# A change to a kernel

A Trainium2 kernel in raw Bass. Each change is traced through the code before it is run; then its result is given, and at the end why.

## The kernel

This version passes the check below. Parts that the changes do not touch are left out, as marked.

~~~python
from contextlib import ExitStack
import numpy as np
import concourse.bass as bass
from concourse import mybir
F32 = mybir.dt.float32
BF16 = mybir.dt.bfloat16
F16 = mybir.dt.float16
I32 = mybir.dt.int32
U32 = mybir.dt.uint32
ALU = mybir.AluOpType
ACT = mybir.ActivationFunctionType
AX = mybir.AxisListType.X
P = 128
B, L, D = 4, 256, 128
NT = B * L // P
H, DK = 16, 8
TOP = 5
PH, NK = 8, 32
KT8 = 8
NE = NK * NK
EH = NE // P
# ... lines 22 to 27 left out
VW = H * (DK + 1) + 24
HW = 32
# ... lines 30 to 116 left out
VC, VSN, VS, VCN = range(4)
def program(nc, a, out):
    with ExitStack() as ctx:
        def sb(name, shape, dt=F32):
            return ctx.enter_context(nc.sbuf_tensor(name, shape, dt))
        sems = {}
        def sem(name):
            if name not in sems:
                sems[name] = ctx.enter_context(nc.semaphore(name))
            return sems[name]
        ps = ctx.enter_context(nc.psum_tensor("ps", [P, 8, 512], F32))
        def bank16(n, k=1):
            return ps[:, n:n + k, :].rearrange("p a c -> p (a c)").bitcast(BF16)
        Gb, Xb, HDb = sb("Gb", [P, EH * NT * P]), sb("Xb", [P, 4096]), sb("HDb", [P, EH * 2 * P])
        Sb, simb = sb("Sb", [P, 5888]), sb("simb", [P, NT * 512])
        Glow, Ghigh = Gb[:, 0:EH * NT * P // 2], Gb[:, EH * NT * P // 2:]
        KTb, xnb, ctxTb = sb("KTb", [P, H // 4 * NT * P]), sb("xnb", [P, NT * D]), sb("ctxTb", [P, NT * P])
        taken = {}
        def over(base, shape):
            n, at = int(np.prod(shape[1:])), taken.get(id(base), 0)
            taken[id(base)] = at + n
            w = base[:, at:at + n]
            if len(shape) == 3:
                return w.rearrange("p (a c) -> p a c", a=shape[1])
            if len(shape) == 4:
                return w.rearrange("p (a c d) -> p a c d", a=shape[1], c=shape[2])
            return w
        ld = {}
        for name, ap in a.items():
# ... lines 146 to 151 stand in the diff
            elif name in ("w_q", "w_qT"):
                ld[name] = over(simb, shape)
            elif name == "keysT":
                ld[name] = over(Ghigh, shape)
            elif name in ("dft", "idft", "ctx", "wkv0T", "wq0T", "wo0T"):
                ld[name] = over(Glow, shape)
            else:
                ld[name] = sb("sb_" + name, shape, ap.dtype)
        ident, ones, cur = ld["ident"], ld["ones"], ld["x"]
        tg = sb("tg", [P, 6])
# ... lines 162 to 167 stand in the diff
        spec = over(Xb, [P, 2, B * P])
        cps = over(Glow, [P, 2, B * H])
        corr = over(Glow, [P, L])
        ew = over(Glow, [P, L])
        sm = sb("sm", [P, 64])
# ... lines 173 to 190 stand in the diff
        tix = sb("tix", [P, 2, 16, 8], U32)
        tixf = sb("tixf", [P, 2, 16, 8])
        cand = sb("cand", [P, 2, PH, CAND])
# ... lines 194 to 219 left out
        KT = KTb[:, :].rearrange("p (j t) -> p j t", j=4)
        QT = Sb[:, 4096:5120].rearrange("p (j t) -> p j t", j=4)
        oT = Sb[:, 0:1024].rearrange("p (g t) -> p g t", g=4)
        V = sb("V", [P, NT, VW])
        ra = Sb[:, 5120:5376].rearrange("p (t d) -> p t d", t=2)
        rb = Sb[:, 5376:5632].rearrange("p (t d) -> p t d", t=2)
        mx = sb("mx", [P, 2, H])
        probs = sb("probs", [P, 2, 4, 512])
        rcp = sb("rcp", [P, 2 * H])
# ... lines 229 to 236 left out
        rt = sb("rt", [P, 8, 16])
        cmp = ctxTb[:, 768:1024].rearrange("p (a t e f) -> p a t e f", a=2, t=2, e=8)
        gu = [Sb[0:IP, 1024:1536], Xb[0:IP, 2816:3328], Xb[0:IP, 3328:3840]]
# ... lines 240 to 250 stand in the diff
        ]
        def loaded(eng, g):
            eng.wait_ge(sem(f"load{g}"), 16 * len(groups[g]))
        @block.sync
        def _(sp):
            for g, names in enumerate(groups):
                for n in names:
                    if n == "dn":
                        sp.wait_ge(sem("G_psum"), 2 * EH)
# ... lines 260 to 265 stand in the diff
                if t % 2 == 0:
                    sp.wait_ge(sem("x4_ready"), t // 2 + 1)
                sp.dma_start(out.rearrange("b (j p) d -> (b j) p d", p=P)[t], cur[:, t, :]).then_inc(sem("stored"), 16)
# ... lines 269 to 276 stand in the diff
                ins.then_inc(sem("pool_chain"), 1)
                n[0] += 1
                g.wait_ge(sem("pool_chain"), n[0])
            loaded(g, 2)
            def look_a(b, q):
                t = 2 * b + q
                g.wait_ge(sem("tix_ready"), t + 1)
                g.tensor_scalar(tixf[:, q, 0:8, :], tix[:, q, 0:8, :], float(NK), None, ALU.mult)
                link(g.tensor_copy(tixf[:, q, 8:16, :], tix[:, q, 8:16, :]))
                xi, yi = tixf[:, q, 0:8, :], tixf[:, q, 8:16, :]
                g.tensor_tensor(candi[:, q, :, 0:8], yi, xi[:, :, 0:1].broadcast_to([P, PH, 8]), ALU.add)
                g.tensor_tensor(candi[:, q, :, 8:12], yi[:, :, 0:4], xi[:, :, 1:2].broadcast_to([P, PH, 4]), ALU.add)
                g.tensor_tensor(candi[:, q, :, 12:16].rearrange("p h (a b) -> p h a b", a=2),
                                yi[:, :, 0:2].unsqueeze(2).broadcast_to([P, PH, 2, 2]),
                                xi[:, :, 2:4].unsqueeze(3).broadcast_to([P, PH, 2, 2]), ALU.add)
                i = g.tensor_tensor(candi[:, q, :, 16:20], xi[:, :, 4:8], yi[:, :, 0:1].broadcast_to([P, PH, 4]), ALU.add)
# ... lines 293 to 308 left out
            def look_d(b, q):
# ... lines 310 to 312 left out
                g.tensor_tensor(h4, h4, candi[:, q, :, :].unsqueeze(2).broadcast_to([P, PH, 8, CAND]),
# ... lines 314 to 324 left out
        def _(act):
            def copy(dst, src, s, scale=1.0):
                act.activation(dst, src, ACT.Copy, scale=scale).then_inc(sem(s), 1)
            loaded(act, 1)
# ... lines 329 to 390 stand in the diff
            for n in range(EH):
                gelu(n)
            soft(0, 0)
# ... lines 394 to 396 left out
            def onehots(b, _):
                act.wait_ge(sem("eT_psum"), b + 1)
                copy(elT[:, :, :].rearrange("p a c -> p (a c)"), ps[:, 3, 0:256], "elT_ready")
                copy(whl[:, 0, :], ps[:, 3, 256:384], "whi_ready", WSCALE)
            def turn_2(b, _):
                act.wait_ge(sem("xn2T_psum"), b + 1)
                copy(xn2T[:, :], ps[:, 4, 0:256], "xn2T_ready")
            def turn_q(b, _):
                act.wait_ge(sem("qT_psum"), b + 1)
                copy(QT[:, :, :].rearrange("p j c -> p (j c)"), ps[:, 6:8, :].rearrange("p a c -> p (a c)"), "QT_ready")
# ... lines 407 to 409 left out
            def prob(b, k):
# ... lines 411 to 414 left out
                act.activation(probs[:, g % 2, 2 * half:2 * half + 2, :], ps[:, 4 + 2 * half:6 + 2 * half, :], ACT.Exp,
                               scale=float(1.0 / np.sqrt(DK))).then_inc(sem("p_ready"), 1)
# ... lines 417 to 429 left out
            def route1(b, _):
                act.wait_ge(sem("ah_psum"), b + 1)
                act.activation(ah[0:AH, :], ps[0:AH, 7, 0:256], ACT.Gelu_apprx_tanh,
                               bias=ld["b1"][:, 0:1]).then_inc(sem("ah_ready"), 1)
            def route2(b, _):
                act.wait_ge(sem("rl_ready"), b + 1)
                act.activation(rt[:, 1, :], rt[:, 0, :], ACT.Exp).then_inc(sem("rexp_ready"), 1)
            def silu(b, n):
# ... lines 438 to 441 left out
                copy(gu[m % 3], ps[0:IP, m % 2, :], "gu_ready")
# ... lines 443 to 453 left out
        def _(v):
            n = [0]
            def link(ins):
# ... lines 457 to 466 stand in the diff
                rsqrt(rs, mv[:, 0:k, 1], k)
                for t in range(k):
                    i = v.tensor_scalar(dst[:, t, :], src[:, t, :], mv[:, t, 0:1], rs[:, 1, t:t + 1],
                                        ALU.subtract, ALU.mult)
                i.then_inc(sem(signal), 1)
            def norm_tiles(tiles):
                k = len(tiles)
                for t, (x, _, _) in enumerate(tiles):
                    i = v.bn_stats(st[:, t, :], x)
                link(i)
                for t in range(k):
                    i = v.bn_aggr(mv[:, t, :], st[:, t, :])
                link(i)
                x, y, u = rs[:, 0, 0:k], rs[:, 1, 0:k], rs[:, 2, 0:k]
                link(v.tensor_scalar(x, mv[:, 0:k, 1], EPS, None, ALU.add))
                link(v.tensor_scalar(u.bitcast(I32), x.bitcast(I32), 1, None, ALU.logical_shift_right))
                v.tensor_scalar(x, x, -0.5, None, ALU.mult)
                link(v.tensor_scalar(y.bitcast(I32), u.bitcast(I32), -1.0, float(0x5f3759df), ALU.mult, ALU.add))
# ... lines 485 to 490 left out
                for t, (src, dst, signal) in enumerate(tiles):
                    i = v.tensor_scalar(dst, src, mv[:, t, 0:1], rs[:, 1, t:t + 1], ALU.subtract, ALU.mult)
                    if t % 2:
                        i.then_inc(sem(signal), 1)
# ... lines 495 to 506 left out
            v.memset(qk[:, :, :, DK:DK + 1], 1.0).then_inc(sem("consts"), 1)
            v.wait_ge(sem("consts"), 1)
# ... lines 509 to 511 left out
            link(v.tensor_copy(posf[:, :], ld["pos"][:, :]))
# ... lines 513 to 517 left out
            for dst, turn, shift in ((A0, 0.25, TWO_PI / 4), (A1, 0.0, 0.0)):
# ... lines 519 to 524 left out
                link(v.scalar_tensor_tensor(dst, k, -C3, dst, ALU.mult, ALU.add))
                link(v.tensor_scalar(dst, dst, shift, None, ALU.add))
                i = v.tensor_scalar(dst, dst, 3.1415925, -3.1415925, ALU.min, ALU.max)
# ... lines 528 to 530 left out
            def rotate(src, c0, at, signal):
                k = len(src)
                for t in range(k):
                    s = src[t].rearrange("p (h a d) -> p h a d", h=H, a=2)
                    cc = cs[:, 0, c0 + t, :].unsqueeze(1).unsqueeze(1).broadcast_to([P, H, 2, 4])
                    ss = cs[:, 1, c0 + t, :].unsqueeze(1).unsqueeze(1).broadcast_to([P, H, 2, 4])
                    v.tensor_tensor(ra[:, t, :].rearrange("p (h a d) -> p h a d", h=H, a=2), s, cc, ALU.mult)
                    link(v.tensor_tensor(rb[:, t, :].rearrange("p (h a d) -> p h a d", h=H, a=2), s, ss, ALU.mult))
                a4, b4 = (w[:, 0:k, :].rearrange("p t (h a d) -> p t h a d", h=H, a=2) for w in (ra, rb))
                for t in range(k):
                    q = qk[:, at + t, :, 0:DK].rearrange("p h (a d) -> p h a d", a=2)
                    v.tensor_tensor(q[:, :, 0, :], a4[:, t, :, 0, :], b4[:, t, :, 1, :], ALU.subtract)
# ... lines 543 to 557 stand in the diff
                link(v.tensor_tensor(t1, x1, y1, ALU.mult))
                i = v.tensor_tensor(dst, t0, t1, op)
                if last:
                    i.then_inc(sem(last), 1)
                else:
                    link(i)
            cross(spec[:, 0, :], qf[:, 0, :], kv[:, KC, :], qf[:, 1, :], kv[:, KS, :], ALU.add)
            cross(spec[:, 1, :], qf[:, 1, :], kv[:, KCN, :], qf[:, 0, :], kv[:, KS, :], ALU.subtract)
# ... lines 566 to 581 stand in the diff
            def wide(x):
                return x.rearrange("p (c d) -> p c d", d=DK)
            t0, t1 = wide(tmp[:, 0:512]), wide(tmp[:, 512:1024])
# ... lines 585 to 621 stand in the diff
                    v.wait_ge(sem("shift_ready"), 1)
                v.tensor_tensor(sim[:, t, :], ps[:, t % 4, :], bshift[:, :], ALU.add).then_inc(sem("sim_ready"), 1)
            def best(b, q):
# ... lines 625 to 628 left out
                s3 = sim[:, t, :].rearrange("p (g k) -> p g k", k=NK)
# ... lines 630 to 632 left out
            def where(b, q):
                s3 = sim[:, 2 * b + q, :].rearrange("p (g k) -> p g k", k=NK)
# ... lines 635 to 637 left out
            def pair(b, q):
# ... lines 639 to 651 left out
                v.tensor_tensor(dd[:, q, :, :], sc[:, q, :, :], sc[:, q, :, 0:1].broadcast_to([P, PH, 8]),
                                ALU.subtract).then_inc(sem("dd_ready"), 1)
# ... lines 654 to 664 left out
            def weight(b, q):
# ... lines 666 to 669 left out
                v.tensor_reduce(eid[:, b % 2, q, :], hot[:, :, :], AX, ALU.add).then_inc(sem("hot_used"), 1)
# ... lines 671 to 675 left out
                v.tensor_tensor(wts[:, b % 2, q, :].rearrange("p (h k) -> p h k", h=PH), ex_[:, q, :, :],
                                zz[:, q, :].unsqueeze(2).broadcast_to([P, PH, 8]), ALU.mult).then_inc(sem("wts_ready"), 1)
# ... lines 678 to 686 left out
            def groups(b, _):
                v.wait_ge(sem("whi_ready"), b + 1)
                v.scalar_tensor_tensor(whl[:, 1, :], ps[:, 3, 256:384], WSCALE, whl[:, 0, :],
                                       ALU.mult, ALU.subtract).then_inc(sem("wlo_ready"), 1)
# ... lines 691 to 716 left out
            def weigh(b, c):
# ... lines 718 to 723 left out
                v.tensor_reduce(W[:, :, :].rearrange("p s c -> p (s c)"),
                                ps[:, 3, :].rearrange("p (c a) -> p c a", a=2), AX, ALU.add).then_inc(sem("W_taken"), 1)
# ... lines 726 to 757 left out
            def neg_max(b, _):
                v.wait_ge(sem("mx_ready"), b * 4 + 4)
                v.tensor_scalar(qk[:, :, :, DK], mx[:, :, :], -1.0, None, ALU.mult).then_inc(sem("mrep_ready"), 1)
            def attend(b, _):
# ... lines 762 to 764 left out
                v.tensor_tensor(att[:, :, :].rearrange("p t (h d) -> p (t h) d", h=H), o[:, :, 0:8],
                                rcp[:, :].unsqueeze(2).broadcast_to([P, 2 * H, DK]), ALU.mult).then_inc(sem("att_ready"), 1)
# ... lines 767 to 780 left out
                link(v.tensor_tensor(R[3][:, :, 0:MK], R[3][:, :, 0:MK], ld["io9"][:, :].unsqueeze(1).broadcast_to([P, 2, MK]), ALU.mult))
# ... lines 782 to 791 left out
                link(v.tensor_tensor(cmp[:, 1, :, :, :], cmp[:, 1, :, :, :], ld["tri"][:, :, :].unsqueeze(1).broadcast_to([P, 2, 8, 8]), ALU.mult))
# ... lines 793 to 814 left out
            def moe_out(b, _):
                x4 = cur[:, 2 * b:2 * b + 2, :]
                v.scalar_tensor_tensor(x4, macc[:, :, :], tg[:, 5:6], x4, ALU.mult, ALU.add).then_inc(sem("x4_ready"), 1)
# ... lines 818 to 834 left out
        @block.tensor
        def _(pe):
            def mm(o, l, r, start=True, stop=True):
# ... lines 838 to 844 stand in the diff
                for k in range(2):
# ... lines 846 to 963 stand in the diff
                elif 2 <= n < EH:
                    pe.wait_ge(sem("G_ready"), n - 1)
                elif n >= EH:
                    pe.wait_ge(sem("G_ready"), n - 3)
                mm(ps[:, G_BANK[n], :], ld["downT"][:, (n // 2) * P:(n // 2) * P + P],
                   xnT[:, (n % 2) * 512:(n % 2) * 512 + 512]).then_inc(sem("G_psum"), 1)
            def similar(t):
                if t >= 4:
                    pe.wait_ge(sem("sim_ready"), t - 3)
# ... lines 973 to 986 stand in the diff
                down_all(n)
            for t in range(4, NT):
                similar(t)
            for n in range(EH, 2 * EH):
                down_all(n)
            loaded(pe, 4)
            def onehots(b, _):
# ... lines 994 to 999 left out
                pe.transpose(ps[:, 3, 0:128], elh[:, 0, :], ident[:, :])
                pe.transpose(ps[:, 3, 128:256], elh[:, 1, :], ident[:, :])
                pe.transpose(ps[:, 3, 256:384], wts[:, b % 2, :, :].rearrange("p a c -> p (a c)"),
                             ident[:, :]).then_inc(sem("eT_psum"), 1)
            def token(b, c):
# ... lines 1005 to 1011 left out
                for t in range(TC):
                    i = mm(w[:, :, t, :], X[:, c % 2, :, t], Y[:, :, :, :, c * TC + t].rearrange("p q e k -> p q (e k)"))
                i.then_inc(sem("W_psum"), 1)
            def mix(b, _):
                pe.wait_ge(sem("HD_ready"), NC * b + NC)
                for t in range(2):
                    for e in range(EH):
                        i = mm(ps[:, 3, t * D:t * D + D], HD[:, e, t * P:t * P + P], ld["upl"][:, e, :], e == 0, e == EH - 1)
                i.then_inc(sem("y1_psum"), 1)
            def turn_2(b, _):
                pe.wait_ge(sem("xn2_ready"), b + 1)
                if b == 0:
                    pe.wait_ge(sem("kt_ready"), NT)
                    pe.wait_ge(sem("v_ready"), NT)
                else:
                    pe.wait_ge(sem("att_ready"), b)
                for t in range(2):
                    i = pe.transpose(ps[:, 4, t * P:t * P + P], xn2[:, t, :], ident[:, :])
                i.then_inc(sem("xn2T_psum"), 1)
            def query(b, _):
                pe.wait_ge(sem("xn2T_ready"), b + 1)
                for t in range(2):
                    o = ps[:, 4, 256 + t * P:256 + t * P + P]
                    mm(o, xn2T[:, t * P:t * P + P], ld["Wq1"][:, :], True, False)
                    i = bias(o, BQ1, 128)
                i.then_inc(sem("q1_psum"), 1)
            def turned(signal):
                for j in range(4):
                    for t in range(2):
                        o = (j % 2) * 256 + t * P
                        i = pe.transpose(ps[:, 6 + j // 2, o:o + P],
                                         qk[:, t, 4 * j:4 * j + 4, :].rearrange("p h w -> p (h w)"), ident[:, :])
                i.then_inc(sem(signal), 1)
# ... lines 1045 to 1049 left out
            def by_query(b, g):
# ... lines 1051 to 1054 left out
                for t in range(2):
                    for r in range(4):
                        row = slice(HW * r, HW * r + HW)
# ... lines 1058 to 1062 left out
            def score_(b, g):
# ... lines 1064 to 1068 left out
                for k in range(2):
                    for r in range(4):
                        row = slice(HW * r, HW * r + HW)
# ... lines 1072 to 1105 left out
            def route1(b, _):
# ... lines 1107 to 1111 left out
                mm(ps[0:AH, 7, 0:256], ld["w1T"][:, :], xn3T[b % 2]).then_inc(sem("ah_psum"), 1)
# ... lines 1113 to 1145 left out
def constants():
    t, f = np.arange(L)[:, None].astype(np.float64), np.arange(P)[None, :].astype(np.float64)
    w = 2 * np.pi / L
    nyq = np.where(np.arange(L) % 2 == 0, 1.0, -1.0)
    c, s = np.cos(w * ((t * f) % L)), np.sin(w * ((t * f) % L))
    sn, cn = s.copy(), c.copy()
    sn[:, 0], cn[:, 0] = nyq, nyq
    dft = np.stack([c, sn, s, cn], 1)
    ic, is_ = 2 * c.T / L, 2 * s.T / L
# ... lines 1155 to 1166 stand in the diff
    return {k: np.ascontiguousarray(v, dtype=np.float32) for k, v in r.items()}
def kernel(**inputs):
    import concourse.bacc as bacc
    from concourse.bass_utils import run_bass_kernel_spmd
    i = {k: np.asarray(v) for k, v in inputs.items()}
    def tiles(x):
        return x.reshape(NT, P, D).transpose(1, 0, 2)
    lay = {
        "x": tiles(i["x"]), "ctx": tiles(i["ctx_1024"]),
        "pos": np.concatenate([i["itok_BxS_0_4095"].reshape(NT, P).T, i["itok_BxS2_1_4095"].reshape(NT, P).T], 1),
# ... lines 1177 to 1184 stand in the diff
        "downT": i["L0_ffn_down_embed"].T, "upl": i["L0_ffn_up_embed"].reshape(EH, P, D).transpose(1, 0, 2),
        "Wq1": i["L1_xattn_W_q"], "Wkv1": i["L1_xattn_W_kv"], "Wo1": i["L1_xattn_W_o"],
        "rw": i["L1_ffn_router_w"].T, "w1T": i["L1_ffn_actor_w1"].T, "b1": i["L1_ffn_actor_b1"][:, None],
        "w2T": np.concatenate([i["L1_ffn_actor_w2"].T, i["L1_ffn_actor_b2"][None]], 0),
        "guT": np.stack([i["L1_ffn_gate_w"], i["L1_ffn_up_w"]], 1).transpose(3, 0, 1, 2),
        "dn": i["L1_ffn_down_w"].reshape(E8, D, IT, IP).transpose(3, 0, 2, 1).reshape(IP, E8 * IT, D),
# ... lines 1191 to 1194 left out
    for name, x in lay.items():
        x = np.ascontiguousarray(x)
        arrays["in_" + name] = x
        aps[name] = nc.dram_tensor("in_" + name, x.shape, mybir.dt.from_np(x.dtype), kind="ExternalInput").ap()
    out = nc.dram_tensor("out_0", (B, L, D), F32, kind="ExternalOutput").ap()
# ... lines 1200 to 1202 left out
~~~

## The check

Each version is built for the chip and then run in the instruction-level simulator with its race detector on. The run must end, and the outputs must be finite and agree with the reference within bounds. A version can fail by a data race, a semaphore race, a deadlock, NaN or inf, wrong values, a read of memory that it has not written, or a refusal by the build. The simulator fills memory that was never written with NaN and refuses most reads of bytes that still belong to an earlier tile.

## Change 1, to the kernel above

~~~diff
--- before.py
+++ after.py
@@ -146,6 +146,8 @@
             shape = list(ap.shape)
             if name == "gates":
                 shape = [P, 4]
+            if name == "bo":
+                continue
             if name == "dn":
                 dnb = sb("dnb", [P, E8 * IT * D])
                 ld[name] = dnb[0:IP, :].rearrange("p (a c) -> p a c", a=E8 * IT)
@@ -162,6 +164,7 @@
         cf = over(Xb, [P, B, 4 * P])
         ctxT = ctxTb
         kv = over(Sb, [P, 5, B * P])
+        dc = over(Sb, [P, 3, P])
         KC, KS, KCN, VVC, VVS = range(5)
         qf = over(Xb, [P, 2, B * P])
         tmp = over(Ghigh, [P, 2048])
@@ -173,18 +176,21 @@
         wcT = over(Glow, [P, 2, B * H])
         wf = over(Glow, [P, 3, B * H])
         aoT = HDb[:, 0:NT * P]
+        mneg = sm[:, 20:21]
         xnf = spec
         xn = xnb[:, :].rearrange("p (t d) -> p t d", t=NT)
         xnT = over(dnb, [P, NT * P])
         st = sb("st", [P, NT, 6])
         mv = sb("mv", [P, NT, 2])
         rs = sb("rs", [P, 4, NT])
-        xc = over(HDb, [P, NT, D])
+        over(HDb, [P, NT * P])
         xcT = over(HDb, [P, NT * P])
         cov = over(Ghigh, [P, D])
         var = sb("var", [P, 4, 16])
         keyS = over(Ghigh, [P, 16, NK])
         M = over(dnb, [P, 512])
+        bo = over(dnb, [P, D])
+        ld["bo"] = bo
         bshift = over(Ghigh, [P, 512])
         sim = simb[:, :].rearrange("p (t c) -> p t c", t=NT)
         top = sb("top", [P, 2, 16, 8])
@@ -240,11 +246,12 @@
         av = Sb[0:IP, 1536:3072].rearrange("p (a c) -> p a c", a=6)
         macc = xnb[:, 768:1024].rearrange("p (t d) -> p t d", t=2)
         assert all(v <= n for v, n in ((taken[id(Glow)], 4096), (taken[id(Ghigh)], 4096), (taken[id(Xb)], 4096), (taken[id(Sb)], 5888)))
+        CW_BANK = [0, 1, 4, 6]
         G_BANK = [6 + n % 2 if n < EH else 4 + n % 4 for n in range(2 * EH)]
         block = ctx.enter_context(nc.Block())
         groups = [
-            ["ctx", "dft"], ["x", "wkv0T", "wq0T", "rows", "ident", "ones", "lrow"],
-            ["idft", "wo0T", "gates", "gamma", "beta", "pos", "io20", "tri", "io9", "io16", "Wkv1"],
+            ["ctx", "dft"], ["x", "wkv0T", "wq0T", "rows", "ident", "ones"],
+            ["idft", "wo0T", "gates", "gamma", "beta", "pos", "bo", "io20", "tri", "io9", "io16", "Wkv1"],
             ["w_q", "w_qT", "keysT", "downT"],
             ["upl", "Wq1", "Wo1"],
             ["rw", "w1T", "b1", "w2T", "guT", "dn"],
@@ -260,6 +267,8 @@
                     src = a[n]
                     if n == "gates":
                         src = src.broadcast_to([P, 4])
+                    if n == "bo":
+                        src = src.broadcast_to([P, D])
                     idx = (slice(None),) * len(ld[n].shape)
                     sp.dma_start(ld[n][idx], src[idx]).then_inc(sem(f"load{g}"), 16)
             for t in range(NT):
@@ -269,8 +278,13 @@
             sp.wait_ge(sem("stored"), 16 * NT)
         @block.gpsimd
         def _(g):
+            g.memset(dc[:, :, :], 0.0).then_inc(sem("dc_clear"), 1)
             g.iota(iox[:, :, :], pattern=[[1, 16], [0, TC]], base=0, channel_multiplier=0,
                    allow_small_or_imprecise_dtypes=True).then_inc(sem("iox_ready"), 1)
+            loaded(g, 1)
+            g.wait_ge(sem("dc_clear"), 1)
+            g.tensor_scalar(dc[0:1, :, :].rearrange("p a c -> p (a c)"), ld["rows"][0:1, 0:384], float(L), None,
+                            ALU.mult).then_inc(sem("dc_ready"), 1)
             g.memset(Y[:, :, :, :, :], 0.0).then_inc(sem("Y_clear"), 1)
             n = [0]
             def link(ins):
@@ -329,62 +343,75 @@
             for b in range(B):
                 act.wait_ge(sem("cf_psum"), b + 1)
                 copy(cf[:, b, :], ps[:, b, :], "cf_ready")
-            act.wait_ge(sem("xnf_psum"), 1)
-            copy(xnf[:, :, :], ps[:, 4:6, :], "xnf_ready")
             loaded(act, 2)
             act.activation(tg[:, 0:4], ld["gates"][:, :], ACT.Tanh).then_inc(sem("tg_ready"), 1)
+            act.wait_ge(sem("kv_psum"), 4)
+            copy(kv[:, KS:KCN + 1, :], ps[:, 1:3, :], "kv_ready")
+            act.wait_ge(sem("kv_psum"), 5)
+            copy(kv[:, VVS, :], ps[:, 6, :], "kv_ready")
+            for k in range(2):
+                act.wait_ge(sem("xnf_psum"), k + 1)
+                copy(xnf[:, k, :], ps[:, 4 + k, :], "xnf_ready")
+            for k in range(2):
+                act.wait_ge(sem("ctxT_psum"), k + 1)
+                copy(ctxT[:, 512 * k:512 * k + 512], ps[:, 7 - k, :], "ctxT_ready")
+            act.wait_ge(sem("q_psum"), 2)
+            copy(qf[:, 1, :], ps[:, 5, :], "qf_ready")
             act.wait_ge(sem("ang_ready"), 1)
             act.activation(cs[:, :, :, :].rearrange("p a t f -> p (a t f)"),
                            ang[:, 0:2, :].rearrange("p a t -> p (a t)"), ACT.Sin).then_inc(sem("cs_ready"), 1)
-            act.wait_ge(sem("kv_psum"), 1)
-            copy(kv[:, 0:4, :], ps[:, 0:4, :], "kv_ready")
-            copy(kv[:, 4, :], ps[:, 6, :], "kv_ready")
-            for k in range(2):
-                act.wait_ge(sem("ctxT_psum"), k + 1)
-                copy(ctxT[:, 512 * k:512 * k + 512], ps[:, 7 * (1 - k), :], "ctxT_ready")
+            act.wait_ge(sem("tg_ready"), 1)
+            act.activation(sm[:, 62:63], tg[:, 0:1], ACT.Exp)
+            def ctx_values(k):
+                act.wait_ge(sem("v_psum"), 2 * k + 2)
+                act.activation(V[:, 2 * k:2 * k + 2, 0:9 * H].rearrange("p t (h d) -> p t h d", h=H)[:, :, :, 0:DK],
+                               ps[:, k, :].rearrange("p (t a h d) -> p t a h d", t=2, a=2, h=H)[:, :, 1, :, :],
+                               ACT.Copy).then_inc(sem("v_ready"), 1)
             def ctx_out(t):
-                act.wait_ge(sem("v_psum"), t + 1)
-                act.wait_ge(sem("ks_ready"), t + 1)
-                act.activation(V[:, t, 0:9 * H].rearrange("p (h d) -> p h d", h=H)[:, :, 0:DK],
-                               ps[:, 6, 128:256].rearrange("p (h d) -> p h d", h=H), ACT.Copy).then_inc(sem("v_ready"), 1)
                 act.wait_ge(sem("kt_psum"), t + 1)
-                copy(KT[:, :, t * P:t * P + P], ps[:, 7, :].rearrange("p (j c) -> p j c", j=4), "kt_ready")
+                copy(KT[:, :, t * P:t * P + P], ps[:, 6 + t % 2, :].rearrange("p (j c) -> p j c", j=4), "kt_ready")
+            act.wait_ge(sem("consts"), 1)
+            for k in range(3):
+                ctx_values(k)
             act.wait_ge(sem("corr_psum"), 1)
-            copy(corr[0:64, :], ps[0:64, 0, 0:L], "corr_ready", 1.0 / DK)
+            copy(corr[0:64, :], ps[0:64, 4, 0:L], "corr_ready", 1.0 / DK)
             ctx_out(0)
             act.wait_ge(sem("corr_max"), 1)
             act.activation(ew[0:64, :], corr[0:64, :], ACT.Exp, bias=sm[0:64, 8:9]).then_inc(sem("ew_ready"), 1)
+            ctx_values(3)
             ctx_out(1)
             act.wait_ge(sem("wcT_psum"), 1)
-            copy(wcT[:, :, :].rearrange("p a c -> p (a c)"), ps[:, 1, 0:128], "wcT_ready")
+            copy(wcT[:, :, :].rearrange("p a c -> p (a c)"), ps[:, 5, 0:128], "wcT_ready")
             act.wait_ge(sem("wf_psum"), 1)
-            copy(wf[:, :, :].rearrange("p a c -> p (a c)"), ps[:, 2, 0:192], "wf_ready")
+            copy(wf[:, :, :].rearrange("p a c -> p (a c)"), ps[:, 4, 0:192], "wf_ready")
             ctx_out(2)
             ctx_out(3)
-            act.wait_ge(sem("ao_psum"), 1)
-            copy(aoT, ps[:, 4:6, :].rearrange("p a c -> p (a c)"), "ao_ready")
+            loaded(act, 3)
+            act.wait_ge(sem("shift_psum"), 1)
+            copy(bshift[:, :], ps[:, 0, :], "shift_ready")
             ctx_out(4)
+            for k in range(2):
+                act.wait_ge(sem("ao_psum"), k + 1)
+                copy(aoT[:, 512 * k:512 * k + 512], ps[:, 4 + k, :], "ao_ready")
+            for t in range(5, NT):
+                ctx_out(t)
+            act.wait_ge(sem("cov_psum"), 1)
+            copy(cov[:, :], ps[:, 4, 0:128], "cov_ready", 1.0 / (NT * P))
+            act.wait_ge(sem("mean_psum"), 1)
+            copy(mneg, ps[:, 5, 0:1], "mean_ready", -1.0)
             act.wait_ge(sem("xn1T_psum"), 1)
-            copy(xnT[:, :], ps[:, 0:2, :].rearrange("p a c -> p (a c)"), "xn1T_ready")
-            ctx_out(5)
-            act.wait_ge(sem("cov_psum"), 1)
-            copy(cov[:, :], ps[:, 5, 128:256], "cov_ready", 1.0 / (NT * P))
-            act.wait_ge(sem("xcT_psum"), 1)
-            copy(xcT[:, :], ps[:, 2:4, :].rearrange("p a c -> p (a c)"), "xcT_ready")
-            ctx_out(6)
-            act.wait_ge(sem("shift_psum"), 1)
-            copy(bshift[:, :], ps[:, 5, :], "shift_ready")
+            copy(xnT[:, :], ps[:, 2:4, :].rearrange("p a c -> p (a c)"), "xn1T_ready")
+            act.wait_ge(sem("mean_ready"), 1)
+            act.activation(xcT[:, :], ps[:, 2:4, :].rearrange("p a c -> p (a c)"), ACT.Identity,
+                           bias=mneg).then_inc(sem("xcT_ready"), 1)
+            act.wait_ge(sem("M_psum"), 1)
+            copy(M[:, :], ps[:, 5, :], "M_ready")
             def gelu(n):
                 act.wait_ge(sem("G_psum"), n + 1)
                 if n == EH:
                     act.wait_ge(sem("sim_ready"), NT)
                 act.activation(G[:, n // 2, 512 * (n % 2):512 * (n % 2) + 512], ps[:, G_BANK[n], :],
                                ACT.Gelu_apprx_tanh).then_inc(sem("G_ready"), 1)
-            act.wait_ge(sem("MT_psum"), 1)
-            copy(tmp[:, 0:512], ps[:, 4, :], "MT_ready")
-            act.wait_ge(sem("M_psum"), 1)
-            copy(M[:, :], ps[:, 4, :], "M_ready")
-            ctx_out(7)
             def soft(b, q):
                 act.wait_ge(sem("dd_ready"), 2 * b + q + 1)
                 act.activation(ex_[:, q, :, :], dd[:, q, :, :], ACT.Exp).then_inc(sem("ex_ready"), 1)
@@ -457,10 +484,11 @@
                 ins.then_inc(sem("dve_chain"), 1)
                 n[0] += 1
                 v.wait_ge(sem("dve_chain"), n[0])
-            def layer_norm(dst, src, k, signal):
-                for t in range(k):
-                    i = v.bn_stats(st[:, t, :], src[:, t, :])
-                link(i)
+            def layer_norm(dst, src, k, signal, stats=True):
+                if stats:
+                    for t in range(k):
+                        i = v.bn_stats(st[:, t, :], src[:, t, :])
+                    link(i)
                 for t in range(k):
                     i = v.bn_aggr(mv[:, t, :], st[:, t, :])
                 link(i)
@@ -543,15 +571,32 @@
                     i = v.tensor_tensor(q[:, :, 1, :], a4[:, t, :, 1, :], b4[:, t, :, 0, :], ALU.add)
                 i.then_inc(sem(signal), 1)
             def ctx_keys(t):
-                v.wait_ge(sem("v_psum"), t + 1)
+                v.wait_ge(sem("v_ready"), t // 2 + 1)
                 if t == 0:
                     v.wait_ge(sem("cs_ready"), 1)
+                if t >= 1:
+                    v.wait_ge(sem("ks_ready"), t)
                 if t >= 2:
                     v.wait_ge(sem("kt_psum"), t - 1)
-                rotate([ps[:, 6, 0:128]], NT + t, t % 2, "ks_ready")
+                rotate([ps[:, t // 2, 256 * (t % 2):256 * (t % 2) + 128]], NT + t, t % 2, "ks_ready")
+            wide4 = "p (b d) -> p b d"
+            v.wait_ge(sem("dc_ready"), 1)
+            for n_, (k, bank, row) in enumerate(((KC, 0, 1), (VVC, 3, 2))):
+                v.wait_ge(sem("kv_psum"), n_ + 1)
+                v.tensor_tensor(kv[:, k, :].rearrange(wide4, b=B), ps[:, bank, :].rearrange(wide4, b=B),
+                                dc[:, row, :].unsqueeze(1).broadcast_to([P, B, P]), ALU.add).then_inc(sem("kvb_ready"), 1)
+            v.wait_ge(sem("tg_ready"), 1)
+            v.wait_ge(sem("xn0_ready"), 1)
+            i = v.scalar_tensor_tensor(cur[:, :, :], ld["bo"][:, :].unsqueeze(1).broadcast_to([P, NT, D]), tg[:, 0:1],
+                                       cur[:, :, :], ALU.mult, ALU.add)
+            i.then_inc(sem("bo_used"), 1)
             v.wait_ge(sem("q_psum"), 1)
-            link(v.tensor_copy(qf[:, :, :], ps[:, 4:6, :]))
+            v.tensor_tensor(qf[:, 0, :].rearrange(wide4, b=B), ps[:, 4, :].rearrange(wide4, b=B),
+                            dc[:, 0, :].unsqueeze(1).broadcast_to([P, B, P]), ALU.add).then_inc(sem("q0_ready"), 1)
             v.wait_ge(sem("kv_ready"), 2)
+            v.wait_ge(sem("kvb_ready"), 2)
+            v.wait_ge(sem("q0_ready"), 1)
+            v.wait_ge(sem("qf_ready"), 1)
             t0, t1 = tmp[:, 0:512], tmp[:, 512:1024]
             def cross(dst, x0, y0, x1, y1, op, last=None):
                 v.tensor_tensor(t0, x0, y0, ALU.mult)
@@ -566,16 +611,18 @@
             v.tensor_reduce(cps[:, :, :].rearrange("p a c -> p (a c)"),
                             spec[:, :, :].rearrange("p a (c d) -> p (a c) d", d=DK), AX, ALU.add).then_inc(sem("cps_ready"), 1)
             ctx_keys(0)
+            ctx_keys(1)
             v.wait_ge(sem("corr_ready"), 1)
             link(v.max(sm[0:64, 0:8], corr[0:64, :]))
             v.tensor_scalar(sm[0:64, 8:9], sm[0:64, 0:1], -1.0, None, ALU.mult).then_inc(sem("corr_max"), 1)
-            ctx_keys(1)
+            ctx_keys(2)
             v.wait_ge(sem("ew_ready"), 1)
             link(v.scalar_tensor_tensor(ew[0:64, :], corr[0:64, :], sm[0:64, TOP - 1:TOP], ew[0:64, :], ALU.is_ge, ALU.mult))
             link(v.tensor_reduce(sm[0:64, 9:10], ew[0:64, :], AX, ALU.add))
             link(v.reciprocal(sm[0:64, 10:11], sm[0:64, 9:10]))
             v.tensor_scalar(ew[0:64, :], ew[0:64, :], sm[0:64, 10:11], None, ALU.mult).then_inc(sem("wc_ready"), 1)
-            ctx_keys(2)
+            ctx_keys(3)
+            ctx_keys(4)
             v.wait_ge(sem("wf_ready"), 1)
             def spread(k):
                 return wf[:, k, :].unsqueeze(2).broadcast_to([P, B * H, DK])
@@ -585,37 +632,35 @@
             vc, vs = wide(kv[:, VVC, :]), wide(kv[:, VVS, :])
             cross(wide(spec[:, 0, :]), vc, spread(0), vs, spread(1), ALU.subtract)
             cross(wide(spec[:, 1, :]), vc, spread(1), vs, spread(2), ALU.add, "of_ready")
-            ctx_keys(3)
-            v.wait_ge(sem("tg_ready"), 1)
-            v.wait_ge(sem("bo_psum"), 1)
-            v.scalar_tensor_tensor(cur[:, :, :], ps[:, 3, 0:128].unsqueeze(1).broadcast_to([P, NT, D]), tg[:, 0:1],
-                                   cur[:, :, :], ALU.mult, ALU.add).then_inc(sem("bo_used"), 1)
-            ctx_keys(4)
-            v.wait_ge(sem("tg_ready"), 1)
+            for t in range(5, NT):
+                ctx_keys(t)
             v.tensor_scalar(tg[:, 5:6], tg[:, 3:4], 0.5, None, ALU.mult)
             link(v.tensor_scalar(tg[:, 4:5], tg[:, 2:3], 1.0 / WSCALE, None, ALU.mult))
-            v.wait_ge(sem("y0_psum"), 1)
-            link(v.scalar_tensor_tensor(cur[:, :, :], ps[:, 2:4, :].rearrange("p a (t d) -> p (a t) d", t=4), tg[:, 0:1],
-                                        cur[:, :, :], ALU.mult, ALU.add))
-            layer_norm(xn, cur, NT, "xn1_ready")
-            ctx_keys(5)
-            v.wait_ge(sem("xn1_ready"), 1)
-            v.wait_ge(sem("mean_psum"), 1)
-            v.tensor_tensor(xc[:, :, :], xn[:, :, :], ps[:, 5, 0:128].unsqueeze(1).broadcast_to([P, NT, D]),
-                            ALU.subtract).then_inc(sem("xc_ready"), 1)
-            ctx_keys(6)
+            v.wait_ge(sem("bo_used"), 1)
+            for k in range(2):
+                r = slice(4 * k, 4 * k + 4)
+                v.wait_ge(sem("y0_psum"), k + 1)
+                link(v.scalar_tensor_tensor(cur[:, r, :], ps[:, k, :].rearrange("p (t d) -> p t d", t=4), tg[:, 0:1],
+                                            cur[:, r, :], ALU.mult, ALU.add))
+                for t in range(4 * k, 4 * k + 4):
+                    i = v.bn_stats(st[:, t, :], cur[:, t, :])
+            link(i)
+            layer_norm(xn, cur, NT, "xn1_ready", False)
             loaded(v, 3)
+            v.wait_ge(sem("mq_psum"), 1)
+            link(v.tensor_copy(var[:, 2, :], ps[:, 5, 0:16]))
+            link(v.tensor_tensor(var[:, 2, :], var[:, 2, :], var[:, 2, :], ALU.mult))
             for k in range(4):
                 v.wait_ge(sem("cw_psum"), k + 1)
-                link(v.tensor_tensor(tmp[:, 512 * k:512 * k + 512], ps[:, k, :],
+                link(v.tensor_tensor(tmp[:, 512 * k:512 * k + 512], ps[:, CW_BANK[k], :],
                                      ld["w_qT"][:, 4 * k:4 * k + 4, :].rearrange("p a c -> p (a c)"), ALU.mult))
                 i = v.tensor_reduce(var[:, 3, 4 * k:4 * k + 4], tmp[:, 512 * k:512 * k + 512].rearrange("p (c d) -> p c d", d=D), AX, ALU.add)
             link(i)
+            link(v.tensor_tensor(var[:, 3, :], var[:, 3, :], var[:, 2, :], ALU.subtract))
             rsqrt(var, var[:, 3, :], 16)
             link(v.tensor_tensor(var[:, 1, :], var[:, 1, :], ld["gamma"][:, :], ALU.mult))
             v.tensor_tensor(keyS[:, :, :], ld["keysT"][:, :, :], var[:, 1, :].unsqueeze(2).broadcast_to([P, 16, NK]),
                             ALU.mult).then_inc(sem("keyS_ready"), 1)
-            ctx_keys(7)
             def similar(t):
                 v.wait_ge(sem("sim_psum"), t + 1)
                 if t == 0:
@@ -838,7 +883,7 @@
                 return pe.matmul(o, l, r, start=start, stop=stop)
             def bias(o, row, w):
                 return mm(o, ones[0:1, 0:P], ld["rows"][0:1, row:row + w], False, True)
-            BQ, BKV, BO0, BQ1, BKV1, BO1 = 0, 128, 384, 512, 640, 896
+            BQ1, BKV1, BO1 = 384, 512, 768
             loaded(pe, 0)
             ctxs, dft, idft = ld["ctx"], ld["dft"], ld["idft"]
             for b in range(B):
@@ -846,118 +891,115 @@
                     i = mm(ps[:, b, :], ctxs[:, 2 * b + k, :], dft[:, k, :, :].rearrange("p a c -> p (a c)"), k == 0, k == 1)
                 i.then_inc(sem("cf_psum"), 1)
             loaded(pe, 1)
+            pe.wait_ge(sem("cf_ready"), B)
+            for bk, var_, w in ((0, VC, 0), (3, VC, 128), (1, VS, 0), (2, VCN, 0), (6, VSN, 128)):
+                for b in range(B):
+                    i = mm(ps[:, bk, b * P:b * P + P], cf[:, b, var_ * P:var_ * P + P], ld["wkv0T"][:, w:w + 128])
+                i.then_inc(sem("kv_psum"), 1)
             pe.wait_ge(sem("xn0_ready"), 1)
             for b in range(B):
                 o = ps[:, 4 + b // 2, (b % 2) * 256:(b % 2) * 256 + 256]
                 for k in range(2):
                     i = mm(o, xn[:, 2 * b + k, :], dft[:, k, 0:2, :].rearrange("p a c -> p (a c)"), k == 0, k == 1)
-            i.then_inc(sem("xnf_psum"), 1)
-            pe.wait_ge(sem("cf_ready"), B)
-            for s, (bk, var_, w) in enumerate(((0, VC, 0), (1, VS, 0), (2, VCN, 0), (3, VC, 128), (6, VSN, 128))):
-                for b in range(B):
-                    o = ps[:, bk, b * P:b * P + P]
-                    i = mm(o, cf[:, b, var_ * P:var_ * P + P], ld["wkv0T"][:, w:w + 128], True, var_ != VC)
-                    if var_ == VC:
-                        i = mm(o, ld["lrow"][0:1, 0:P], ld["rows"][0:1, BKV + w:BKV + w + 128], False, True)
-            i.then_inc(sem("kv_psum"), 1)
-            pe.wait_ge(sem("xnf_ready"), 1)
+                if b % 2:
+                    i.then_inc(sem("xnf_psum"), 1)
+            def ctx_turned(k):
+                for t in range(4):
+                    i = pe.transpose(ps[:, 7 - k, t * P:t * P + P], ctxs[:, 4 * k + t, :], ident[:, :])
+                i.then_inc(sem("ctxT_psum"), 1)
+            ctx_turned(0)
+            pe.wait_ge(sem("kv_ready"), 2)
+            ctx_turned(1)
+            pe.wait_ge(sem("xnf_ready"), 2)
             for k in range(2):
                 for b in range(B):
-                    o = ps[:, 4 + k, b * P:b * P + P]
-                    i = mm(o, xnf[:, b // 2, (b % 2) * 256 + k * P:(b % 2) * 256 + k * P + P], ld["wq0T"][:, :], True, k == 1)
-                    if k == 0:
-                        i = mm(o, ld["lrow"][0:1, 0:P], ld["rows"][0:1, BQ:BQ + 128], False, True)
-            i.then_inc(sem("q_psum"), 1)
-            for k in range(2):
-                if k:
-                    pe.wait_ge(sem("kv_ready"), 1)
-                for t in range(4):
-                    i = pe.transpose(ps[:, 7 * (1 - k), t * P:t * P + P], ctxs[:, 4 * k + t, :], ident[:, :])
-                i.then_inc(sem("ctxT_psum"), 1)
+                    i = mm(ps[:, 4 + k, b * P:b * P + P],
+                           xnf[:, b // 2, (b % 2) * 256 + k * P:(b % 2) * 256 + k * P + P], ld["wq0T"][:, :])
+                i.then_inc(sem("q_psum"), 1)
             loaded(pe, 2)
-            pe.wait_ge(sem("ctxT_ready"), 2)
-            pe.wait_ge(sem("kv_ready"), 2)
+            pe.wait_ge(sem("kvb_ready"), 2)
             def ctx_kv(t):
-                if t >= 1:
-                    pe.wait_ge(sem("v_ready"), t)
-                mm(ps[:, 6, 0:256], ctxT[:, t * P:t * P + P], ld["Wkv1"][:, :], True, False)
-                bias(ps[:, 6, 0:256], BKV1, 256).then_inc(sem("v_psum"), 1)
+                pe.wait_ge(sem("ctxT_ready"), t // 4 + 1)
+                o = ps[:, t // 2, 256 * (t % 2):256 * (t % 2) + 256]
+                mm(o, ctxT[:, t * P:t * P + P], ld["Wkv1"][:, :], True, False)
+                bias(o, BKV1, 256).then_inc(sem("v_psum"), 1)
             def ctx_turn(t):
                 pe.wait_ge(sem("ks_ready"), t + 1)
-                if t >= 1:
-                    pe.wait_ge(sem("kt_ready"), t)
+                if t >= 2:
+                    pe.wait_ge(sem("kt_ready"), t - 1)
+                else:
+                    pe.wait_ge(sem("ctxT_ready"), 2)
                 for j in range(4):
-                    i = pe.transpose(ps[:, 7, j * P:j * P + P],
+                    i = pe.transpose(ps[:, 6 + t % 2, j * P:j * P + P],
                                      qk[:, t % 2, 4 * j:4 * j + 4, :].rearrange("p h w -> p (h w)"), ident[:, :])
                 i.then_inc(sem("kt_psum"), 1)
-            ctx_kv(0)
+            for t in range(6):
+                ctx_kv(t)
             pe.wait_ge(sem("cps_ready"), 1)
             for k in range(2):
-                i = mm(ps[0:64, 0, 0:L], cps[:, k, :], idft[:, k, :], k == 0, k == 1)
+                i = mm(ps[0:64, 4, 0:L], cps[:, k, :], idft[:, k, :], k == 0, k == 1)
             i.then_inc(sem("corr_psum"), 1)
             ctx_turn(0)
-            ctx_kv(1)
+            ctx_kv(6)
+            ctx_kv(7)
             ctx_turn(1)
-            ctx_kv(2)
+            ctx_turn(2)
             pe.wait_ge(sem("wc_ready"), 1)
+            pe.wait_ge(sem("qf_ready"), 1)
             for k in range(2):
-                i = pe.transpose(ps[:, 1, k * 64:k * 64 + 64], ew[0:64, k * P:k * P + P], ident[0:64, 0:64])
+                i = pe.transpose(ps[:, 5, k * 64:k * 64 + 64], ew[0:64, k * P:k * P + P], ident[0:64, 0:64])
             i.then_inc(sem("wcT_psum"), 1)
+            pe.wait_ge(sem("corr_ready"), 1)
             pe.wait_ge(sem("wcT_ready"), 1)
             for s, var_ in enumerate((VC, VS, VCN)):
                 for k in range(2):
-                    i = mm(ps[:, 2, s * 64:s * 64 + 64], dft[:, k, var_, :], wcT[:, k, :], k == 0, k == 1)
+                    i = mm(ps[:, 4, s * 64:s * 64 + 64], dft[:, k, var_, :], wcT[:, k, :], k == 0, k == 1)
             i.then_inc(sem("wf_psum"), 1)
-            mm(ps[:, 3, 0:128], ones[0:1, 0:P], ld["rows"][0:1, BO0:BO0 + 128]).then_inc(sem("bo_psum"), 1)
-            ctx_turn(2)
-            ctx_kv(3)
+            ctx_turn(3)
+            ctx_turn(4)
+            loaded(pe, 3)
+            w_q, w_qT, keysT = ld["w_q"], ld["w_qT"], ld["keysT"]
+            for c in range(16):
+                i = mm(ps[:, 0, c * NK:c * NK + NK], ld["beta"][:, c:c + 1].broadcast_to([P, P]), keysT[:, c, :])
+            i.then_inc(sem("shift_psum"), 1)
             pe.wait_ge(sem("of_ready"), 1)
+            pe.wait_ge(sem("wf_ready"), 1)
             for b in range(B):
                 o = ps[:, 4 + b // 2, (b % 2) * 256:(b % 2) * 256 + 256]
                 for k in range(2):
                     i = mm(o, spec[:, k, b * P:b * P + P], idft[:, k, :], k == 0, k == 1)
-                if b == 1:
-                    ctx_turn(3)
-                    ctx_kv(4)
-            i.then_inc(sem("ao_psum"), 1)
-            pe.wait_ge(sem("ao_ready"), 1)
-            pe.wait_ge(sem("wf_ready"), 1)
-            pe.wait_ge(sem("bo_used"), 1)
-            for t in range(NT):
-                o = ps[:, 2 + t // 4, (t % 4) * P:(t % 4) * P + P]
-                i = mm(o, aoT[:, t * P:t * P + P], ld["wo0T"][:, :])
-            i.then_inc(sem("y0_psum"), 1)
-            ctx_turn(4)
-            ctx_kv(5)
+                if b % 2:
+                    i.then_inc(sem("ao_psum"), 1)
+            pe.wait_ge(sem("shift_ready"), 1)
+            for k in range(2):
+                pe.wait_ge(sem("ao_ready"), k + 1)
+                for t in range(4):
+                    c = (4 * k + t) * P
+                    i = mm(ps[:, k, t * P:t * P + P], aoT[:, c:c + P], ld["wo0T"][:, :])
+                i.then_inc(sem("y0_psum"), 1)
+            for t in range(5, NT):
+                ctx_turn(t)
             pe.wait_ge(sem("xn1_ready"), 1)
             for t in range(NT):
-                i = mm(ps[:, 5, 0:128], ld["ones"][:, P:2 * P], xn[:, t, :], t == 0, t == NT - 1)
+                i = mm(ps[:, 4, 0:128], xn[:, t, :], xn[:, t, :], t == 0, t == NT - 1)
+            i.then_inc(sem("cov_psum"), 1)
+            for t in range(NT):
+                i = mm(ps[:, 5, 0:1], xn[:, t, :], ones[:, P:P + 1], t == 0, t == NT - 1)
             i.then_inc(sem("mean_psum"), 1)
             for t in range(NT):
-                i = pe.transpose(ps[:, t // 4, (t % 4) * P:(t % 4) * P + P], xn[:, t, :], ident[:, :])
+                i = pe.transpose(ps[:, 2 + t // 4, (t % 4) * P:(t % 4) * P + P], xn[:, t, :], ident[:, :])
             i.then_inc(sem("xn1T_psum"), 1)
-            ctx_turn(5)
-            ctx_kv(6)
-            pe.wait_ge(sem("xc_ready"), 1)
-            for t in range(NT):
-                i = mm(ps[:, 5, 128:256], xc[:, t, :], xc[:, t, :], t == 0, t == NT - 1)
-            i.then_inc(sem("cov_psum"), 1)
-            for t in range(NT):
-                i = pe.transpose(ps[:, 2 + t // 4, (t % 4) * P:(t % 4) * P + P], xc[:, t, :], ident[:, :])
-            i.then_inc(sem("xcT_psum"), 1)
-            ctx_turn(6)
-            ctx_kv(7)
-            loaded(pe, 3)
             pe.wait_ge(sem("cov_ready"), 1)
-            pe.wait_ge(sem("xcT_ready"), 1)
-            w_q, w_qT, keysT = ld["w_q"], ld["w_qT"], ld["keysT"]
             for c in range(16):
-                i = mm(ps[:, c // 4, (c % 4) * P:(c % 4) * P + P], w_q[:, c * P:c * P + P], cov[:, :])
+                if c == 12:
+                    pe.wait_ge(sem("kt_ready"), NT - 1)
+                i = mm(ps[:, CW_BANK[c // 4], (c % 4) * P:(c % 4) * P + P], w_q[:, c * P:c * P + P], cov[:, :])
                 if c % 4 == 3:
                     i.then_inc(sem("cw_psum"), 1)
+            pe.wait_ge(sem("mean_ready"), 1)
             for c in range(16):
-                i = mm(ps[:, 5, c * NK:c * NK + NK], ld["beta"][:, c:c + 1].broadcast_to([P, P]), keysT[:, c, :])
-            i.then_inc(sem("shift_psum"), 1)
+                i = mm(ps[:, 5, c:c + 1], w_q[:, c * P:c * P + P], mneg)
+            i.then_inc(sem("mq_psum"), 1)
             def down_all(n):
                 if n == 0:
                     pe.wait_ge(sem("kt_ready"), NT)
@@ -973,14 +1015,10 @@
                 mm(ps[:, t % 4, :], xcT[:, t * P:t * P + P], M[:, :]).then_inc(sem("sim_psum"), 1)
             pe.wait_ge(sem("keyS_ready"), 1)
             for c in range(16):
-                i = mm(ps[NK * (c % 4):NK * (c % 4) + NK, 4, (c // 4) * P:(c // 4) * P + P], keyS[:, c, :], w_qT[:, c, :])
-            i.then_inc(sem("MT_psum"), 1)
-            pe.wait_ge(sem("MT_ready"), 1)
-            for c in range(4):
-                i = pe.transpose(ps[:, 4, c * P:c * P + P], tmp[:, c * P:c * P + P], ident[:, :])
+                i = mm(ps[:, 5, c * NK:c * NK + NK], w_qT[:, c, :], keyS[:, c, :])
             i.then_inc(sem("M_psum"), 1)
-            ctx_turn(7)
             pe.wait_ge(sem("M_ready"), 1)
+            pe.wait_ge(sem("xcT_ready"), 1)
             for t in range(4):
                 similar(t)
             for n in range(EH):
@@ -1155,12 +1193,10 @@
     ic[0], is_[0] = 1.0 / L, nyq / L
     ones = np.ones((P, 2 * P))
     ones[:, P:] = 1.0 / (NT * P)
-    lrow = np.zeros((1, P))
-    lrow[0, 0] = L
     tri = np.tile((np.arange(8)[None, :] < np.arange(8)[:, None])[None], (P, 1, 1))
     r = {
         "dft": dft.reshape(2, P, 4, P).transpose(1, 0, 2, 3), "idft": np.stack([ic, is_], 1),
-        "ident": np.eye(P), "ones": ones, "lrow": lrow, "tri": tri,
+        "ident": np.eye(P), "ones": ones, "tri": tri,
         "io16": np.tile(16 * np.arange(EH)[None], (P, 1)),
         "io20": np.tile(np.arange(CAND)[None], (P, 1)), "io9": np.tile(np.arange(MK)[None] - 9, (P, 1)),
     }
@@ -1177,8 +1213,9 @@
         "gates": np.concatenate([i["g_xattn"], i["g_ffn"]])[None],
         "wq0T": i["L0_xattn_Wq"].T, "wkv0T": np.concatenate([i["L0_xattn_Wk"].T, i["L0_xattn_Wv"].T], 1),
         "wo0T": i["L0_xattn_Wo"].T,
-        "rows": np.concatenate([i["L0_xattn_bq"], i["L0_xattn_bk"], i["L0_xattn_bv"], i["L0_xattn_bo"],
+        "rows": np.concatenate([i["L0_xattn_bq"], i["L0_xattn_bk"], i["L0_xattn_bv"],
                                 i["L1_xattn_b_q"], i["L1_xattn_b_kv"], i["L1_xattn_b_o"]])[None],
+        "bo": i["L0_xattn_bo"][None],
         "w_q": i["L0_ffn_w_q"], "w_qT": i["L0_ffn_w_q"].reshape(D, 16, P).transpose(2, 1, 0),
         "keysT": i["L0_ffn_keys"].transpose(3, 2, 0, 1).reshape(P, 16, NK),
         "gamma": i["L0_ffn_bn_gamma"].reshape(16, P).T, "beta": i["L0_ffn_bn_beta"].reshape(16, P).T,
~~~

### Trace

1. Hunks in diff order.
   - Loader: skips `bo` in the allocation loop. `dc` is added in Sb, `mneg` is `sm[:, 20:21]`, `xc` becomes a placeholder, and `bo` goes in dnb.
   - Tables: `CW_BANK = [0, 1, 4, 6]`; `lrow` leaves group 1 and `bo` joins group 2 with a broadcast source.
   - Pool: clears `dc`, then scales `rows` into it (`dc_clear`, `dc_ready`).
   - ACT: kv, xnf and ctxT copies are reordered, and a qf copy is added. `ctx_values(k)` copies V by pairs and `ctx_out` copies only KT, from banks 6 and 7. The aoT, xnT, xcT, M and bshift copies move.
   - DVE: `layer_norm` gains `stats`, `ctx_keys` gets new waits, and biases come from `dc`. `bo` is added early, y0 comes in halves, and the variance subtracts a squared mean.
   - PE: bank plan and order are rewritten.
   - Host: `lrow` is gone, and `rows` loses bo.

2. Space. `kv` takes 2560 floats of Sb, so `dc` is 2560..2943, below QT at 4096. In dnb, xnT 1024 + M 512 + bo 128 = 1664. The passing kernel already places 1536 there, and the width is E8*IT*D, a multiple of 1024 if E8 is 8 (its line is left out), so 2048 at least. The placeholder keeps xcT at 1024 in HDb, behind aoT.

3. Who writes `dc` and `bo` before they are read? `memset(dc)` increments `dc_clear`, Pool waits for it, and `loaded(g, 1)` covers `rows`. DVE waits `dc_ready`. Rows 0, 1, 2 hold bq, bk, bv times L in partition 0, the zero frequency, matching KC row 1, VVC row 2 and q row 0. For `bo`, DVE waits `tg_ready`, which ACT gives after `loaded(act, 2)`, and `bo` is in group 2. `BQ1, BKV1, BO1 = 384, 512, 768` match the shorter `rows`.

4. First kv trips. PE after `cf_ready` 4 writes bank 0 (KC), 3 (VVC), 1 (KS), 2 (KCN), 6 (VVS). ACT at `kv_psum` 4 copies banks 1:3 into KS:KCN+1, and at 5 copies bank 6. DVE takes banks 0 and 3 at counts 1 and 2. The mapping is right. `ctx_turned(0)` uses fresh bank 7, and `ctx_turned(1)` uses bank 6 after `kv_ready` 2. The q matmuls reuse banks 4 and 5 after `xnf_ready` 2, then DVE reads bank 4 and ACT bank 5, so no bank has two readers at once.

5. ctx banks. `ctx_kv(t)` writes bank t//2: t=0,1 in bank 0, t=6,7 in bank 3, after `kvb_ready` 2 and `kv_ready` 2. Could ACT and DVE collide in one bank? The Trainium skill's PSUM page says that two engines reading one bank and quadrant collide. `ctx_values(k)` waits `v_psum` 2k+2 and the keys wait `v.wait_ge(sem("v_ready"), t // 2 + 1)`, so DVE enters bank k only after ACT left it. For t=7 the value is 4, the fourth call's increment. That closes it.

6. Turns. `ctx_turn(0)` and `(1)` use banks 6 and 7 after `ctxT_ready` 2. `ctx_turn(4)` waits `kt_ready` 3, meaning t=2 was copied out of bank 6. DVE at t=7 waits `kt_psum` 6, given by `ctx_turn(5)`, which stands after y0 on PE. y0 needs `ao_ready` 2, and ACT gets there through `ctx_out(4)`, needing `kt_psum` 5 from the earlier `ctx_turn(4)`. There is no cycle.

7. Middle section. corr in bank 4 follows `cps_ready`, itself after DVE read q there. wcT in bank 5 waits `qf_ready`. wf in bank 4 waits `corr_ready`. ao waits `wf_ready`. The shift group in bank 0 follows `ctx_turn(4)`, where `ks_ready` 5 shows bank 0 was read. y0 in banks 0 and 1 waits `shift_ready`, with t=2,3 already rotated.

8. Norm section. cov goes in bank 4 and mean in bank 5 after `xn1_ready`, itself behind both ao copies through y0. Transposes into banks 2 and 3 come after all keys. cw uses banks 0, 1, 4 (after `cov_ready`) and 6 (after `kt_ready` 7, which includes t=6). mq in bank 5 waits `mean_ready`. Variance is the raw second moment minus the squared mean of q, the same quantity as before. M waits `keyS_ready`, which follows DVE's mq read. `lhsT = w_qT[:, c, :]` gives M with D on partitions and NK columns per c, directly the shape `similar` wants.

9. Counters of changed signals, including unchanged consumers. Removed from `ctx_out(t)`: one `v_ready` increment per t, eight in all. Added: `ACT.Copy).then_inc(sem("v_ready"), 1)` in `ctx_values`, called for k = 0, 1, 2 in the loop and once as `ctx_values(3)`. The total is now 4. `kt_ready` still gets eight.

10. Which other lines wait on `v_ready`? The PE's `turn_2`, outside every hunk, has under `if b == 0:` the lines `pe.wait_ge(sem("kt_ready"), NT)` and `pe.wait_ge(sem("v_ready"), NT)`. NT = B * L // P = 4 * 256 // 128 = 8. `kt_ready` reaches 8; `v_ready` stops at 4.

11. Could an unseen line supply the other four? The old PE line `pe.wait_ge(sem("v_ready"), t)` guarded reuse of bank 6 tile by tile with exactly eight `ctx_out` increments, so that kernel needed no further source. No printed line adds one. The line that calls `turn_2` is left out, but its partners are printed: ACT's `turn_2` waits `xn2T_psum`, PE's `query` waits `xn2T_ready`, and the layer-1 queries start there.

12. Consequence. At b = 0 PE stops in `turn_2` with `v_ready` at 4 against 8. `xn2T_psum` is never incremented, ACT waits at `xn2T_psum` 1, DVE lacks later PE results, and sync's `x4_ready` wait for the first store never completes.

13. Weighing. Bank reuse, biases, shapes and buffer sharing traced above close, and no earlier race appears on the printed lines. The short count is certain on every schedule. The forecast is a hang at the first `turn_2`, with ACT's halved `v_ready` increments meeting the unchanged wait for NT.

Verdict before the run: it deadlocks (chance of passing: 3 in 100).

### Result

The version deadlocked.

~~~text
DeadlockException: Deadlock detected!
simulate(): machine quiescent with 38 timeline(s) still parked — deadlock:
  core 0 I-172: parked on SemWait { wait: SyncWait { sync_type: semaphore, id: 116, ant_name: Some("pk_ready"), wait_mode: sem_ge_imm, wait_value: Some(5), wait_reg: None }, receive_overhead_ns: 35 }
  core 0 I-2111: parked on SemWait { wait: SyncWait { sync_type: semaphore, id: 215, ant_name: Some("q1_psum"), wait_mode: sem_ge_imm, wait_value: Some(1), wait_reg: None }, receive_overhead_ns: 11 }
  core 0 I-3781: parked on SemWait { wait: SyncWait { sync_type: semaphore, id: 136, ant_name: Some("v_ready"), wait_mode: sem_ge_imm, wait_value: Some(8), wait_reg: None }, receive_overhead_ns: 29 }
  core 0 I-552: parked on SemWait { wait: SyncWait { sync_type: semaphore, id: 167, ant_name: Some("xn2T_psum"), wait_mode: sem_ge_imm, wait_value: Some(1), wait_reg: None }, receive_overhead_ns: 8 }
[cut]
~~~

## Trying a fix

Steps 9 to 12 found this fault. The message's I-3781 is parked on `v_ready` at wait value 8, which is NT in PE's `turn_2`, while the four `ctx_values` calls give 4. I-552 on `xn2T_psum` 1 is the ACT wait of step 12. The repair halves the awaited count.

~~~diff
--- before.py
+++ after.py
@@ -1061,5 +1061,5 @@
                 if b == 0:
                     pe.wait_ge(sem("kt_ready"), NT)
-                    pe.wait_ge(sem("v_ready"), NT)
+                    pe.wait_ge(sem("v_ready"), NT // 2)
                 else:
                     pe.wait_ge(sem("att_ready"), b)
~~~

The four `ctx_values` calls bring `v_ready` to 4, and each covers two tiles of V, so a wait for NT // 2 = 4 means that all eight are written. The DVE waits of t // 2 + 1 already use that count. The run reached `turn_2`, so the earlier sections did not deadlock. What remains is a race in the later layers, a wrong value, or another stale count that the stop hid. Chance of passing: 86 in 100.

The patched version passed the check.

The pass confirms that 4 increments satisfy `turn_2` and that no second fault shows up in the check; the patched version was not run on a chip. The patch cures the fault: the fourth increment follows the copy of the last two tiles. It gives up nothing of the change.

## Why change 1 failed

The deciding rule comes from the code: a wait for more than the total of all increments never ends. Before the change, one `v_ready` increment per `ctx_out(t)` made the total equal to NT, and that equality protected the wait in `turn_2`.

The debugging page of the Trainium skill lists unsatisfiable semaphore waits as a cause of hangs, so a chip would hang too (not run).

The trace in hindsight. The forecast was right, and steps 9 and 10 decided it. Step 11 rested in part on left-out lines when it excluded another source; the parked wait and the pass with `NT // 2` settle that doubt.

The dnb width in step 2 rested on an unseen E8, and the pass of the patched version shows that the build takes the layout.

To carry over. When a change batches a producer so that one increment covers several tiles, recount that semaphore's total and check every wait on it against the new count, including waits in later phases outside the diff. Rescale those that still count tiles.
